# A change to a kernel

A Trainium2 kernel in raw Bass. Each change is traced through the code before it is run; then its result is given, and at the end why.

## The inputs

From the reference program:

~~~python
kernel_name = 'mk_audio_tower_d1_tok_audfeat512_r4_2c1d9d'
~~~

The reference program's inputs, by name, type and shape:

~~~text
x: float32 [8, 32, 750]
L0_tok_W_ve: float32 [128, 32]
L0_tok_b_ve: float32 [128]
L0_tok_W_lin: float32 [128, 128]
L0_tok_b_lin: float32 [128]
L0_attn_gamma: float32 [128]
L0_attn_w_qkv: float32 [128, 1536]
L0_attn_temperature: float32 [8, 1, 1]
L0_attn_w_out: float32 [512, 128]
L0_ffn_Wr: float32 [128, 8]
L0_ffn_br: float32 [8]
L0_ffn_W1: float32 [8, 128, 512]
L0_ffn_b1: float32 [8, 512]
L0_ffn_W2: float32 [8, 512, 128]
L0_ffn_b2: float32 [8, 128]
~~~

## The kernel

This version passes the check below. Parts that the changes do not touch are left out, as marked.

~~~python
from contextlib import ExitStack
import concourse.bass as bass
from concourse import mybir
ALU = mybir.AluOpType
ACT = mybir.ActivationFunctionType
AX = mybir.AxisListType.X
F32 = mybir.dt.float32
F16 = mybir.dt.float16
BF16 = mybir.dt.bfloat16
I32 = mybir.dt.int32
U32 = mybir.dt.uint32
B, C, T, D = 8, 32, 750, 128
H, DH = 8, 64
HD = H * DH
HP = H // 2
E, F = 8, 512
FC = F // D
KA = C + 1
KS = 64 + KA
NT, TOK = 6, 125
NTOK = B * T
# ... lines 22 to 28 left out
TILE = 256
BLK = TILE // 128
NTILES = (2 * NTOK + E * (TILE - 1)) // TILE
REGION = NTOK + TILE
SPARE = NTILES - 2 * NTOK // TILE + 1
ROWS = E * REGION + SPARE * TILE
TAIL = 6
# ... lines 36 to 46 stand in the diff
    ("sim", 1), ("scatter", 3), ("clamp", 1), ("roots", 1), ("scores", 1), ("exps", 1), ("probs", 1),
]
SCHEDULE = [(name, s - lag) for s in range(B + 3) for name, lag in STAGES if 0 <= s - lag < B]
def emitted_before(name, b, other):
    at = SCHEDULE.index((name, b))
    return sum(n == other for n, _ in SCHEDULE[:at])
def audio_tower(nc, x, w_ve, b_ve, w_lin, b_lin, gamma, w_qkv, temperature, w_out,
                w_r, b_r, w1, b1, w2, b2, out, rows, parts, dbg=None):
    with ExitStack() as ctx:
        def sb(name, shape, dt=F32):
            return ctx.enter_context(nc.sbuf_tensor(name, shape, dt))
        def pb(name, shape, dt=F32):
            return ctx.enter_context(nc.psum_tensor(name, shape, dt))
        def sem(name):
            return ctx.enter_context(nc.semaphore(name))
# ... lines 62 to 67 left out
        wg_sb = sb("wg_sb", [D, 3 * HD])
# ... lines 69 to 71 left out
        wr_sb = sb("wr_sb", [D, E])
        br_sb = sb("br_sb", [128, E])
# ... lines 74 to 80 stand in the diff
        wlinT = sb("wlinT", [D, D])
        wc1T = sb("wc1T", [D, KA])
# ... lines 83 to 90 left out
        big = sb("big", [128, 8, NT * D])
# ... lines 92 to 94 left out
        SR = sb("SR", [KS, B, T])
        R = sb("R", [KS, 2, NC2])
# ... lines 97 to 115 left out
        rho2 = sb("rho2", [TOK, 3, NT])
        h2 = sb("h2", [TOK, B * NT, D])
        x2 = sb("x2", [TOK, 2, NT, D])
# ... lines 119 to 131 left out
        xrow = sb("xrow", [TOK, 2, NT, ROWF])
        xrow16 = xrow[:, :, :, :].bitcast(F16)
        wraw = sb("wraw", [128, 2, WCH])
        w1h = sb("w1h", [128, E * F], F16)
# ... lines 136 to 142 stand in the diff
        tindex = sb("tindex", [128, NTILES])
        cnt = sb("cnt", [128, E])
# ... lines 145 to 147 left out
        past, past2 = (u_sb[:, i, 0:NTILES * E].rearrange("p (t e) -> p t e", e=E) for i in range(2))
        et = sb("et", [128, NTILES])
        et8 = sb("et8", [128, NTILES])
# ... lines 151 to 169 stand in the diff
        ps_norm = pb("ps_norm", [128, 512])
        ps_sim = pb("ps_sim", [128, 512])
        ps_tok2 = pb("ps_tok2", [128, 2, 512])
        GRAM = ps_tok[0:KA, 2 * KA * NT:2 * KA * NT + KA]
        TOKS = ps_tok[0:TOK, 0:2 * KA * NT].rearrange("p (j k) -> p j k", k=2 * KA)
        PT = ps_small[:, 0:KA]
# ... lines 176 to 179 left out
        NK = ps_norm[:, 0:HP * DH]
        SIM = ps_sim[:, 0:HP * DH]
        UNION = ps_qk[:, 0, :]
        TOK2 = ps_tok2[0:TOK, :, 0:3 * NC2].rearrange("p a (j n) -> p a j n", n=NC2)
        XPS = [ps_tok[:, :].bitcast(F16), ps_small[:, :].bitcast(F16)]
# ... lines 185 to 191 stand in the diff
        spares = sem("spares")
# ... lines 193 to 199 stand in the diff
        h_high = sem("h_high")
        h_low = sem("h_low")
# ... lines 202 to 208 stand in the diff
        load = {n: sem(f"load_{n}") for n in (
            "x0", "x1", "wlin", "wve", "bve", "blin", "gamma", "wqkv", "temp", "wout", "wr", "br")}
        consts = sem("consts")
# ... lines 212 to 234 left out
        weigh3 = sem("weigh3")
        rank_read = sem("rank_read")
        def chained(semaphore):
            count = [0]
            def step(eng, ins):
                count[0] += 1
                ins.then_inc(semaphore, 1)
                eng.wait_ge(semaphore, count[0])
            return step
# ... lines 244 to 254 stand in the diff
        def _(sp):
            for g in range(2):
# ... lines 257 to 264 left out
            sp.dma_start(temp_sb[:, :], temperature.rearrange("h a b -> (a b) h").to_broadcast((128, H))).then_inc(load["temp"], 16)
            sp.dma_start(wout_sb[:, :, :], w_out.rearrange("(p r) n -> r p n", r=128)).then_inc(load["wout"], 16)
            sp.dma_start(br_sb[:, :], b_r.rearrange("(a e) -> a e", a=1).to_broadcast((128, E))).then_inc(load["br"], 16)
            w1v = w1.rearrange("e d f -> d e f")
            w2v = w2.rearrange("e (c p) n -> p e c n", p=128)
# ... lines 270 to 287 stand in the diff
                         ).then_inc(spares, 16)
            sp.wait_ge(table_ready, 2)
            for e in range(E):
                first = sp.value_load(pads[0:1, e:e + 1], min_val=0, max_val=E * REGION - TILE)
                sp.dma_start(rows[bass.ds(first, TILE), :].rearrange("(p r) n -> p (r n)", r=BLK),
                             zrow[:, :]).then_inc(padded, 16)
            for i in range(2):
# ... lines 295 to 314 stand in the diff
                if s < B:
                    if s >= 4:
# ... lines 317 to 338 left out
        def _(pool):
            step = chained(ch_pool)
            made = [0]
            def const(ins):
                made[0] += 1
                ins.then_inc(consts, 1)
                pool.wait_ge(consts, made[0])
            const(pool.memset(ones[:, :], 1.0))
            const(pool.memset(ones16[:, :], 1.0))
            const(pool.memset(onesb[:, :], 1.0))
            const(pool.memset(decay[:, :], DECAY))
            const(pool.memset(lift[:, 0:1], UP_TOKEN / 2 * LN2))
# ... lines 351 to 360 stand in the diff
            const(pool.iota(ksteps[:, :], [[TILE, KT]], base=0, channel_multiplier=0,
                            allow_small_or_imprecise_dtypes=True))
            const(pool.iota(tindex[:, :], [[1, NTILES]], base=0, channel_multiplier=0,
                            allow_small_or_imprecise_dtypes=True))
            const(pool.iota(em8[:, :], [[1, E]], base=-E, channel_multiplier=0,
                      allow_small_or_imprecise_dtypes=True))
            const(pool.iota(ebase[:, :], [[REGION, E]], base=0, channel_multiplier=0,
# ... lines 368 to 394 stand in the diff
                                   ALU.subtract).then_inc(done["split_lo"], 1)
                pool.wait_ge(done["split_lo"], b + 1)
                tail = xrow[:, b % 2, :, D + 4:D + 6]
                pool.tensor_copy(tail, dests[:, NT * b:NT * b + NT, :]).then_inc(tail_ready, 1)
            def scatter(b):
                pool.wait_ge(done["place"], b + 1)
                pool.wait_ge(done["split_lo"], b + 1)
                pool.wait_ge(tail_ready, b + 1)
                for c in range(2):
                    for j in range(NT):
                        pool.indirect_dma_start(
# ... lines 406 to 426 stand in the diff
            def copied(n, dst, src, scale=1.0):
                act.wait_ge(setup_ps, n + 1)
                act.activation(dst, src, ACT.Copy, scale=scale).then_inc(setup_sb, 1)
# ... lines 430 to 437 left out
            act.wait_ge(consts, 9)
            act.wait_ge(setup_ps, 5)
            act.activation(R[0:KA, 0, :], ps_tok[0:KA, 0:NC2], ACT.Copy).then_inc(setup_sb, 1)
            act.activation(R[0:KA, 1, :], ps_tok[0:KA, 0:NC2], ACT.Copy).then_inc(setup_sb, 1)
            copied(5, ik[:, KA:2 * KA], ps_small[0:KA, 0:KA], 1.0 / D)
# ... lines 443 to 457 stand in the diff
                    act.wait_ge(done["kappa"], b - 1)
                act.activation(sT[:, b % 2], TOKS[:, :, 0:KA], ACT.Copy).then_inc(done["copy_s"], 1)
            def root(dst, src, up):
                step(act, act.activation(dst, src, ACT.Ln, scale=2.0 ** up))
# ... lines 462 to 464 left out
            def rho(b):
                act.wait_ge(done["var"], b + 1)
                root(kap[:, 3, :], kap[:, 2, :], UP_TOKEN).then_inc(done["rho"], 1)
            def rho2_(b):
                act.wait_ge(done["var2"], b + 1)
                root(rho2[:, 2, :], rho2[:, 1, :], 0).then_inc(done["rho2"], 1)
            def roots(b):
# ... lines 472 to 475 left out
            def copy_gram(b):
# ... lines 477 to 480 left out
            def copy_turn(b):
# ... lines 482 to 484 left out
            def copy_k(b):
# ... lines 486 to 490 left out
            def exps(b):
# ... lines 492 to 510 left out
            def square(b):
# ... lines 512 to 514 left out
                act.activation(sq_sb[:, :, :].rearrange("p (a j) n -> p a j n", a=2), TOK2[:, :, :, 0:D],
                               ACT.Square).then_inc(done["square"], 1)
            def split_hi(b):
# ... lines 518 to 520 left out
                act.activation(xrow16[:, b % 2, :, 0:D], x2[:, b % 2], ACT.Copy).then_inc(done["split_hi"], 1)
                act.wait_ge(lg_ready, b + 1)
# ... lines 523 to 554 stand in the diff
            for g in range(2):
                step(dve, dve.memset(diff[:, g, 0:1], 0.0))
                dve.wait_ge(load[f"x{g}"], 16)
                step(dve, dve.tensor_tensor(diff[:, g, 1:T], x_sb[:, g, 1:T], x_sb[:, g, 0:T - 1], ALU.subtract))
                step(dve, dve.tensor_scalar(rl0[:, g:g + 1], diff[:, g, T - 1:T], 10.0, None, ALU.mult))
                dve.wait_ge(consts, 9)
                dve.tensor_tensor_scan(lr[:, g, :], decay[:, :], diff[:, g, :], 0.0, ALU.mult,
                                       ALU.add).then_inc(scans, 1)
                dve.tensor_tensor_scan(rl[:, g, ::-1], decay[:, :], diff[:, g, ::-1], rl0[:, g:g + 1],
                                       ALU.mult, ALU.add).then_inc(scans, 1)
                if g == 0:
# ... lines 566 to 572 stand in the diff
                    dve.wait_ge(load["gamma"], 16)
                    dve.wait_ge(load["wqkv"], 16)
                    dve.tensor_scalar(wg_sb[:, :], wqkv_sb[:, :], gamma_sb[:, :], None, ALU.mult).then_inc(setup_dve, 1)
                    dve.wait_ge(load["blin"], 16)
                    dve.wait_ge(setup_sb, 2)
                    dve.tensor_tensor(wc1T[:, C:KA], wc1T[:, C:KA], blin_sb[:, :], ALU.add).then_inc(setup_dve, 1)
            def var(b):
                dve.wait_ge(done["copy_s"], b + 1)
                if b >= 1:
                    dve.wait_ge(done["kappa"], b)
                dve.tensor_tensor(quad[:, :, :], TOKS[:, :, KA:2 * KA], sT[:, b % 2], ALU.mult).then_inc(quad_read, 1)
                dve.wait_ge(quad_read, b + 1)
                step(dve, dve.tensor_reduce(kap[:, 0, :], quad[:, :, :], AX, ALU.add))
                step(dve, dve.tensor_scalar(kap[:, 1, :], kap[:, 0, :], EPS, TINY2 / D, ALU.add, ALU.mult))
                dve.tensor_tensor(kap[:, 2, :], kap[:, 0, :], kap[:, 1, :], ALU.max).then_inc(done["var"], 1)
# ... lines 588 to 591 left out
            def kappa(b):
# ... lines 593 to 599 left out
            def prods(b):
# ... lines 601 to 608 left out
            def clamp(b):
# ... lines 610 to 612 left out
            def scores(b):
# ... lines 614 to 616 left out
                wide = lambda a: a.rearrange("p (h e) -> p h e", e=1).to_broadcast((128, HP, DH))
# ... lines 618 to 628 left out
                dve.tensor_tensor(z3, z3, wide(zm[:, :]), ALU.subtract).then_inc(done["scores"], 1)
            def probs(b):
# ... lines 631 to 640 left out
            def var2(b):
                dve.wait_ge(done["square"], b + 1)
                wide = lambda a, n: a.rearrange("p (a j k) -> p a j k", a=2, k=1).to_broadcast((TOK, 2, 3, n))
                four = lambda t: t.rearrange("p (a j) n -> p a j n", a=2)
# ... lines 645 to 647 left out
                dve.tensor_reduce(rho2[:, 0, :], sq_sb[:, :, :], AX, ALU.add).then_inc(h2_read, 1)
                dve.wait_ge(h2_read, b + 1)
                dve.tensor_scalar(rho2[:, 1, :], rho2[:, 0, :], 1.0 / D, EPS, ALU.mult,
                                  ALU.add).then_inc(done["var2"], 1)
            def norm2(b):
                wide = lambda a, n: a.rearrange("p (a j k) -> p a j k", a=2, k=1).to_broadcast((TOK, 2, 3, n))
                four = lambda t: t.rearrange("p (a j) n -> p a j n", a=2)
                dve.wait_ge(done["rho2"], b + 1)
# ... lines 656 to 662 stand in the diff
                dve.tensor_tensor(four(lg[:, b % 2]), TOK2[:, :, :, D + 1:NC2], wide(rho2[:, 2, :], E),
                                  ALU.mult).then_inc(done["norm2"], 1)
                dve.wait_ge(done["norm2"], b + 1)
# ... lines 666 to 673 left out
            def top2(b):
                l, o, tail = lg[:, b % 2], oh[:, b % 2], xrow[:, b % 2, :, D:ROWF]
                wide = lambda a: a.to_broadcast((TOK, NT, E))
# ... lines 677 to 691 left out
                dve.tensor_tensor(mask[:, b % 2], o[:, 0], o[:, 1], ALU.add).then_inc(done["top2"], 1)
# ... lines 693 to 702 left out
            def place(b):
                dve.wait_ge(done["rank"], b + 1)
                base = ebase[0:TOK, :].rearrange("p (j e) -> p j e", j=1).to_broadcast((TOK, NT, E))
                dve.tensor_tensor(rk[:, :, :], RANK, base, ALU.add).then_inc(rank_read, 1)
                dve.wait_ge(rank_read, b + 1)
                for c in range(2):
                    step(dve, dve.tensor_tensor(rk2[:, c], oh[:, b % 2, c], rk[:, :, :], ALU.mult))
                step(dve, dve.tensor_reduce(posf[:, :, :], rk2[:, :, :, :], AX, ALU.add))
                if b >= 2:
                    dve.wait_ge(sent[b % 2], 16 * 2 * NT * (b // 2))
                dve.wait_ge(weighed, b + 1)
                dve.tensor_copy(pos[:, b % 2], posf[:, :, :]).then_inc(done["place"], 1)
            here = dict(var=var, kappa=kappa, prods=prods, clamp=clamp, var2=var2, scores=scores, probs=probs, norm2=norm2, top2=top2, place=place)
            for name, b in SCHEDULE:
                if name in here:
                    here[name](b)
            dve.wait_ge(count_ps, 1)
            mid = lambda a, n: a.rearrange("p (e k) -> p e k", k=1).to_broadcast((128, a.shape[1], n))
            last = lambda a, n: a.rearrange("p (e k) -> p e k", e=1).to_broadcast((128, n, a.shape[1]))
# ... lines 722 to 725 left out
            dve.tensor_copy(pads[:, :], padf[:, :]).then_inc(table_ready, 1)
# ... lines 727 to 730 left out
            step(dve, dve.tensor_reduce(cstart[:, :], past2[:, :, :], AX, ALU.add))
            step(dve, dve.tensor_tensor(cstart[:, :], tindex[:, :], cstart[:, :], ALU.subtract))
            step(dve, dve.tensor_scalar(rowf[:, :], et[:, :], float(REGION), None, ALU.mult))
# ... lines 734 to 748 stand in the diff
                for q in range(2):
# ... lines 750 to 782 stand in the diff
                h = h2[:, NT * b:NT * b + NT, :].rearrange("p j n -> p (j n)")
                step(dve, dve.tensor_tensor(y1, y1, y2, ALU.add))
                dve.tensor_tensor(y1, y1, h, ALU.add).then_inc(summed, 1)
        @block.tensor
# ... lines 787 to 793 stand in the diff
            pe.wait_ge(setup_dve, 4)
            made(pe.matmul(ps_qk[:, 1, 0:KA], lhsT=wlinT[:, :], rhs=vext[:, :], start=True, stop=True))
# ... lines 796 to 804 left out
            for p in range(HP):
                last = pe.matmul(ps_tok2[:, 0, KA * p:KA * p + KA], lhsT=wg_sb[:, 2 * HD + 128 * p:2 * HD + 128 * p + 128],
# ... lines 807 to 810 left out
            def tokens(b):
# ... lines 812 to 816 left out
                for j in range(NT):
                    last = pe.matmul(TOKS[:, j, :], lhsT=SR[0:KA, b, TOK * j:TOK * j + TOK], rhs=ik[:, :],
                                     start=True, stop=True)
                last.then_inc(done["tokens"], 1)
            def gram(b):
                pe.wait_ge(done["kappa"], b + 1)
                for j in range(NT):
                    last = pe.matmul(GRAM, lhsT=spT[:, b % 2, j, :], rhs=spT[:, b % 2, j, :],
                                     start=(j == 0), stop=(j == NT - 1))
                last.then_inc(done["gram"], 1)
            def turn(b):
# ... lines 828 to 832 left out
                for j in range(NT):
                    last = pe.transpose(ps_tok2[0:KA, j // 3, TOK * (j % 3):TOK * (j % 3) + TOK],
# ... lines 835 to 868 left out
            def union(b):
# ... lines 870 to 873 left out
                for p in range(HP):
                    last = pe.matmul(UNION[:, D * p:D * p + D], lhsT=attn[:, b % 2, p, :], rhs=wout_sb[:, p, :],
# ... lines 876 to 884 left out
            def pt(b):
                pe.wait_ge(done["copy_u"], b + 1)
                bank_small("pt", b)
                for p in range(HP):
                    last = pe.matmul(PT, lhsT=u_sb[:, b % 2, D * p:D * p + D], rhs=vT[:, p, :],
# ... lines 890 to 894 left out
            def tokens2(b):
# ... lines 896 to 900 left out
                for j in range(NT):
                    last = pe.matmul(TOK2[:, j // 3, j % 3, :], lhsT=SR[:, b, TOK * j:TOK * j + TOK], rhs=R[:, b % 2, :],
# ... lines 903 to 916 left out
            here = dict(tokens=tokens, gram=gram, turn=turn, qk=qk, norms=norms, sim=sim, union=union, pt=pt,
                        px=px, tokens2=tokens2, rank=rank)
            for name, b in SCHEDULE:
                if name in here:
                    here[name](b)
            pe.wait_ge(counted, B)
            pe.wait_ge(rank_read, B)
# ... lines 924 to 986 stand in the diff
def kernel(**inputs):
    import numpy as _np
# ... lines 989 to 998 left out
    rows = nc.dram_tensor("rows", (ROWS, ROWF), F32).ap()
    parts = nc.dram_tensor("parts", (2 * NTOK, D), F32).ap()
# ... lines 1001 to 1003 left out
~~~

## The check

Each version is built for the chip and then run in the instruction-level simulator with its race detector on. The run must end, and the outputs must be finite and agree with the reference within bounds. A version can fail by a data race, a semaphore race, a deadlock, NaN or inf, wrong values, a read of memory that it has not written, or a refusal by the build. The simulator fills memory that was never written with NaN and refuses most reads of bytes that still belong to an earlier tile.

## Change 1, to the kernel above

~~~diff
--- before.py
+++ after.py
@@ -36,11 +36,13 @@
 ROWF = D + TAIL
 KT = NTOK // TILE + 1
 FAR = float(1 << 14)
+XB = 4
 WCH = 1024
 WS = 16.0
-CHUNKS = [(k, n) for k in ("w1", "w2", "b1") for n in range(E * F // WCH)] + [("b2", 0)]
+CHUNKS = [(k, n) for k in ("w1", "w2") for n in range(E * F // WCH)] + [("b2", 0)]
+CHUNK_STEP = 3
 STAGES = [
-    ("tokens2", 3), ("tokens", 0), ("square", 3), ("copy_s", 0), ("var2", 3), ("var", 0), ("rho2", 3),
+    ("split_w", 0), ("tokens2", 3), ("tokens", 0), ("square", 3), ("copy_s", 0), ("var2", 3), ("var", 0), ("rho2", 3),
     ("rho", 0), ("union", 2), ("copy_u", 2), ("norm2", 3), ("kappa", 0), ("split_hi", 3), ("gram", 0),
     ("copy_gram", 0), ("pt", 2), ("copy_pt", 2), ("top2", 3), ("turn", 0), ("copy_turn", 0), ("split_lo", 3),
     ("px", 2), ("copy_px", 2), ("qk", 1), ("copy_k", 1), ("rank", 3), ("prods", 1), ("place", 3), ("norms", 1),
@@ -74,7 +76,7 @@
         ident = sb("ident", [128, 128])
         ident16 = sb("ident16", [128, 128], F16)
         ones = sb("ones", [128, 128])
-        ones16 = sb("ones16", [128, TILE], F16)
+        ones16 = sb("ones16", [128, 128], F16)
         tri = sb("tri", [128, 128], BF16)
         onesb = sb("onesb", [128, 128], BF16)
         cmat = sb("cmat", [D, NC2])
@@ -136,7 +138,7 @@
         w1l = sb("w1l", [128, E * F], F16)
         w2h = sb("w2h", [128, E * F], F16)
         w2l = sb("w2l", [128, E * F], F16)
-        b1h = sb("b1h", [128, E * F], F16)
+        w1row = sb("w1row", [128, 2, WCH])
         b2h = sb("b2h", [64, E * D], F16)
         zrow = sb("zrow", [128, BLK * ROWF])
         ksteps = sb("ksteps", [128, KT])
@@ -151,19 +153,21 @@
         cstart = sb("cstart", [128, NTILES])
         rowf = sb("rowf", [128, NTILES])
         padf = sb("padf", [128, E])
-        table = sb("table", [128, NTILES, 4], I32)
+        table = sb("table", [128, NTILES, 2], I32)
         pads = sb("pads", [128, E], I32)
-        xin = sb("xin", [128, 2, BLK, ROWF])
-        xin16 = xin[:, :, :, :].bitcast(F16)
+        flat = big[:, :, :].rearrange("p a n -> p (a n)")
+        xin_flat, ysb_flat = flat[:, 0:XB * BLK * ROWF], flat[:, 4 * NT * D:4 * NT * D + XB * BLK * D]
+        xin = xin_flat.rearrange("p (u r n) -> p u r n", u=XB, r=BLK)
+        xin16 = xin_flat.bitcast(F16).rearrange("p (u r n) -> p u r n", u=XB, r=BLK)
+        ysb = ysb_flat.rearrange("p (u r n) -> p u r n", u=XB, r=BLK)
         over1, over2 = wqkv_sb[:, :].bitcast(F16), wg_sb[:, :].bitcast(F16)
         hhi = over1[:, 0:4 * 512].rearrange("p (u f n) -> p u f n", u=2, f=FC)
         xT = over1[:, 4 * 512:6 * 512].rearrange("p (u s n) -> p u s n", u=2, s=2)
         hlo = over2[:, 0:4 * 512].rearrange("p (u f n) -> p u f n", u=2, f=FC)
-        ysb = wg_sb[:, 1024:1536].rearrange("p (u r n) -> p u r n", u=2, r=BLK)
         mine = sb("mine", [128, 2, BLK, 2])
         both = sb("both", [128, 2, BLK, 2, 2])
-        cwd = sb("cwd", [128, 2, BLK, 2])
-        dst = sb("dst", [128, 2, BLK], U32)
+        cwd = sb("cwd", [128, XB, BLK, 2])
+        dst = sb("dst", [128, XB, BLK], U32)
         ps_tok = pb("ps_tok", [128, 512])
         ps_small = pb("ps_small", [128, 512])
         ps_qk = pb("ps_qk", [128, 2, 512])
@@ -185,7 +189,7 @@
         HPS = [ps_qk[:, :, :].rearrange("p a n -> p (a n)"), ps_tok2[:, :, :].rearrange("p a n -> p (a n)")]
         YPS = [ps_norm[:, 0:BLK * D], ps_sim[:, 0:BLK * D]]
         wload = [sem("wload0"), sem("wload1")]
-        wscaled = sem("wscaled")
+        wshifted = sem("wshifted")
         whigh = sem("whigh")
         wlow = sem("wlow")
         zeroed = sem("zeroed")
@@ -193,7 +197,7 @@
         padded = sem("padded")
         count_ps = sem("count_ps")
         table_ready = sem("table_ready")
-        x_in = [sem("x_in0"), sem("x_in1")]
+        x_in = [sem(f"x_in{i}") for i in range(XB)]
         x_ps = sem("x_ps")
         x_sbuf = sem("x_sbuf")
         h_ps = sem("h_ps")
@@ -202,7 +206,7 @@
         y_ps = sem("y_ps")
         y_sbuf = sem("y_sbuf")
         weights = sem("weights")
-        y_sent = [sem("y_sent0"), sem("y_sent1")]
+        y_sent = [sem(f"y_sent{i}") for i in range(XB)]
         y_in = [sem(f"y_in{i}") for i in range(4)]
         summed = sem("summed")
         stored = [sem(f"stored{i}") for i in range(4)]
@@ -244,11 +248,26 @@
         def split_of(kind, n):
             at = slice(WCH * n, WCH * n + WCH)
             if kind == "w1":
-                return w1h[:, at], w1l[:, at], slice(0, 128)
+                return w1h[:, at], w1l[:, at]
             if kind == "w2":
-                return w2h[:, at], w2l[:, at], slice(0, 128)
-            to = b1h if kind == "b1" else b2h
-            return to[0:1, at], to[32:33, at], None
+                return w2h[:, at], w2l[:, at]
+            return b2h[0:1, :], b2h[32:33, :]
+        def loads_before(k):
+            return sum(3 if kind == "w1" else 2 for j, (kind, _) in enumerate(CHUNKS[:k + 1]) if j % 2 == k % 2)
+        def over_tiles(eng, body, first, end):
+            at = min(-(-max(first, 1) // XB) * XB, end)
+            for t in range(first, at):
+                body(t, t // XB, t % XB)
+            loops = (at // XB, end // XB)
+            if loops[0] < loops[1]:
+                with eng.Fori(*loops) as i:
+                    for v in range(XB):
+                        body(XB * i + v, i, v)
+                at = XB * loops[1]
+            for t in range(at, end):
+                body(t, t // XB, t % XB)
+        def since(t, n):
+            return not isinstance(t, int) or t >= n
         block = ctx.enter_context(nc.Block())
         SETUP = ["wlinT", "wc1T", "cr", "aT", "ax", "kk", "q", "k", "v"]
         @block.sync
@@ -270,18 +289,21 @@
             for k, (kind, n) in enumerate(CHUNKS):
                 if k >= 2:
                     sp.wait_ge(wlow, k - 1)
-                raw = wraw[:, k % 2, :]
+                raw, row = wraw[:, k % 2, :], w1row[1:128, k % 2, :]
                 if kind == "w1":
-                    for i in range(2):
-                        sp.dma_start(raw[:, F * i:F * i + F], w1v[:, 2 * n + i, :]).then_inc(wload[k % 2], 16)
+                    at = slice(2 * n, 2 * n + 2)
+                    sp.dma_start(raw[1:128, :].rearrange("p (e f) -> p e f", e=2), w1v[1:D, at, :]).then_inc(wload[k % 2], 16)
+                    sp.dma_start(raw[0:1, :].rearrange("p (e f) -> p e f", e=2),
+                                 b1[at].rearrange("(a e) f -> a e f", a=1)).then_inc(wload[k % 2], 16)
+                    sp.dma_start(row.rearrange("p (e f) -> p e f", e=2),
+                                 w1v[0:1, at, :].to_broadcast((D - 1, 2, F))).then_inc(wload[k % 2], 16)
                 elif kind == "w2":
                     for i in range(2):
                         sp.dma_start(raw[:, F * i:F * i + F].rearrange("p (c n) -> p c n", n=D),
                                      w2v[:, 2 * n + i]).then_inc(wload[k % 2], 16)
                 else:
-                    src = (b1 if kind == "b1" else b2).rearrange("(a e) f -> a (e f)", a=1)[:, WCH * n:WCH * n + WCH]
                     for r in (0, 32):
-                        sp.dma_start(raw[r:r + 1, :], src).then_inc(wload[k % 2], 16)
+                        sp.dma_start(raw[r:r + 1, :], b2.rearrange("(a e) f -> a (e f)", a=1)).then_inc(wload[k % 2], 16)
             sp.wait_ge(zeroed, 3)
             sp.dma_start(rows[E * REGION:ROWS, :].rearrange("(s p r) n -> p s (r n)", p=128, r=BLK),
                          zrow[:, :].rearrange("p (a n) -> p a n", a=1).to_broadcast((128, SPARE, BLK * ROWF))
@@ -295,20 +317,18 @@
                 sp.wait_ge(sent[i], 16 * NT * B)
             sp.wait_ge(spares, 16)
             sp.wait_ge(padded, 16 * E)
-            def load_tile(t, u, reused=True):
-                if reused:
-                    sp.wait_ge(x_ps, t - 1)
-                    sp.wait_ge(weights, t - 1)
+            def load_tile(t, i, v):
+                if since(t, XB):
+                    sp.wait_ge(x_ps, t - XB + 1)
+                    sp.wait_ge(weights, t - XB + 1)
                 first = sp.value_load(table[0:1, bass.ds(t, 1), 0:1], min_val=0, max_val=ROWS - TILE)
-                sp.dma_start(xin[:, u].rearrange("p r n -> p (r n)"),
-                             rows[bass.ds(first, TILE), :].rearrange("(p r) n -> p (r n)", r=BLK)).then_inc(x_in[u], 16)
-            for u in range(2):
-                load_tile(u, u, False)
-            with sp.Fori(1, NTILES // 2) as i:
-                for u in range(2):
-                    load_tile(2 * i + u, u)
-            for i in range(2):
-                sp.wait_ge(y_sent[i], 16 * BLK * NTILES // 2)
+                sp.dma_start(xin[:, v].rearrange("p r n -> p (r n)"),
+                             rows[bass.ds(first, TILE), :].rearrange("(p r) n -> p (r n)", r=BLK)).then_inc(x_in[v], 16)
+            for t in range(XB):
+                load_tile(t, 0, t)
+            over_tiles(sp, load_tile, XB, NTILES)
+            for v in range(XB):
+                sp.wait_ge(y_sent[v], 16 * BLK * ((NTILES - v + XB - 1) // XB))
             pv = parts.rearrange("(c b j p) n -> p c b j n", c=2, b=B, p=TOK)
             ov = out.rearrange("b (j p) n -> p b j n", p=TOK)
             for s in range(B + 2):
@@ -351,10 +371,11 @@
             const(pool.memset(lift[:, 1:2], UP_HEAD / 2 * LN2))
             const(pool.memset(attn[:, :, :, :], 0.0))
             const(pool.memset(msum[:, 0, :], 0.0))
+            const(pool.memset(x2[:, :, :, 0:1], 1.0))
             const(pool.memset(R[32:64, :, :], 0.0))
             const(pool.affine_select(out=ident[:, :], in_=ones[:, :], compare_op=ALU.is_equal, fill=0.0,
                                base=0, pattern=[[-1, 128]], channel_multiplier=1))
-            const(pool.affine_select(out=ident16[:, :], in_=ones16[:, 0:128], compare_op=ALU.is_equal, fill=0.0,
+            const(pool.affine_select(out=ident16[:, :], in_=ones16[:, :], compare_op=ALU.is_equal, fill=0.0,
                                base=0, pattern=[[-1, 128]], channel_multiplier=1))
             const(pool.affine_select(out=tri[:, :], in_=onesb[:, :], compare_op=ALU.is_gt, fill=0.0,
                                base=0, pattern=[[1, 128]], channel_multiplier=-1))
@@ -368,27 +389,31 @@
                       allow_small_or_imprecise_dtypes=True))
             const(pool.iota(dests[:, :, :], [[TOK, B * NT], [NTOK, 2]], base=-int(FAR), channel_multiplier=1,
                       allow_small_or_imprecise_dtypes=True))
-            step(pool, pool.memset(SR[32:64, :, :], 0.0))
-            step(pool, pool.memset(SR[32:33, :, :], 1.0))
-            pool.memset(zrow[:, :], 0.0).then_inc(zeroed, 1)
-            pool.wait_ge(zeroed, 1)
-            pool.memset(b1h[:, :], 0.0).then_inc(zeroed, 1)
-            pool.wait_ge(zeroed, 2)
-            pool.memset(b2h[:, :], 0.0).then_inc(zeroed, 1)
-            pool.wait_ge(zeroed, 3)
+            for b in range(B):
+                step(pool, pool.memset(SR[32:64, b, :], 1.0))
             for b in range(B):
                 g, i = b // GB, b % GB
                 pool.wait_ge(scans, 2 * g + 2)
                 pool.tensor_tensor(SR[0:C, b, :], lr[C * i:C * i + C, g, :], rl[C * i:C * i + C, g, :],
                                    ALU.add).then_inc(smooth, 1)
                 pool.wait_ge(smooth, b + 1)
-            for k, (kind, n) in enumerate(CHUNKS):
-                pool.wait_ge(whigh, k + 1)
-                high, low, r = split_of(kind, n)
-                if kind[0] == "b":
-                    high, r = low, slice(32, 33)
-                pool.tensor_tensor(low, wraw[r, k % 2, :], high, ALU.subtract).then_inc(wlow, 1)
-                pool.wait_ge(wlow, k + 1)
+            for n, area in enumerate((w1row[0:1, :, :], b2h[:, :], zrow[:, :])):
+                pool.memset(area, 0.0).then_inc(zeroed, 1)
+                pool.wait_ge(zeroed, n + 1)
+            def split_w(s):
+                for k in range(CHUNK_STEP * s, min(CHUNK_STEP * (s + 1), len(CHUNKS))):
+                    kind, n = CHUNKS[k]
+                    if kind == "w1":
+                        pool.wait_ge(wload[k % 2], 16 * loads_before(k))
+                        pool.tensor_tensor(wraw[:, k % 2, :], wraw[:, k % 2, :], w1row[:, k % 2, :],
+                                           ALU.subtract).then_inc(wshifted, 1)
+                        pool.wait_ge(wshifted, n + 1)
+                    pool.wait_ge(whigh, k + 1)
+                    high, low = split_of(kind, n)
+                    r = slice(32, 33) if kind == "b2" else slice(0, 128)
+                    pool.scalar_tensor_tensor(low, wraw[r, k % 2, :], WS * WS if kind == "b2" else WS,
+                                              low if kind == "b2" else high, ALU.mult, ALU.subtract).then_inc(wlow, 1)
+                    pool.wait_ge(wlow, k + 1)
             def split_lo(b):
                 pool.wait_ge(done["split_hi"], b + 1)
                 pool.tensor_tensor(xrow16[:, b % 2, :, D:2 * D], x2[:, b % 2], xrow16[:, b % 2, :, 0:D],
@@ -406,21 +431,21 @@
                             rows, bass.IndirectOffsetOnAxis(ap=pos[:, b % 2, c, j:j + 1], axis=0),
                             xrow[:, b % 2, j, :], None).then_inc(sent[b % 2], 16)
             for name, b in SCHEDULE:
-                if name == "split_lo":
+                if name == "split_w":
+                    split_w(b)
+                elif name == "split_lo":
                     split_lo(b)
                 elif name == "scatter":
                     scatter(b)
-            def send(t, u):
+            bound = pool.alloc_register("bound")
+            def send(t, i, v):
                 pool.wait_ge(y_sbuf, t + 1)
-                pool.wait_ge(table_ready, 2)
+                pool.reg_alu(bound, pool.to_reg(t + 2 * NTOK), 2 * NTOK - 1, op=ALU.min)
                 for r in range(BLK):
                     pool.indirect_dma_start(
-                        parts, bass.IndirectOffsetOnAxis(ap=dst[:, u, r:r + 1], axis=0), ysb[:, u, r, :], None,
-                        bounds_check=bound, oob_is_err=False).then_inc(y_sent[u], 16)
-            bound = pool.to_reg(2 * NTOK - 1)
-            with pool.Fori(0, NTILES // 2) as i:
-                for u in range(2):
-                    send(2 * i + u, u)
+                        parts, bass.IndirectOffsetOnAxis(ap=dst[:, v, r:r + 1], axis=0), ysb[:, v, r, :], None,
+                        bounds_check=bound, oob_is_err=False).then_inc(y_sent[v], 16)
+            over_tiles(pool, send, 0, NTILES)
         @block.scalar
         def _(act):
             step = chained(ch_act)
@@ -443,15 +468,19 @@
             copied(6, qk_w[:, 0:HD], ps_qk[0:KA, 0, :])
             copied(7, qk_w[:, HD:2 * HD], ps_qk[0:KA, 1, :])
             copied(8, vT[:, :, :], ps_tok2[:, 0, 0:HP * KA].rearrange("p (h k) -> p h k", k=KA))
-            act.wait_ge(zeroed, 3)
-            for k, (kind, n) in enumerate(CHUNKS):
-                act.wait_ge(wload[k % 2], 32 * (k // 2 + 1))
-                high, low, r = split_of(kind, n)
-                for r, to in ([(r, high)] if r else [(slice(0, 1), high), (slice(32, 33), low)]):
-                    step(act, act.activation(wraw[r, k % 2, :], wraw[r, k % 2, :], ACT.Copy,
-                                             scale=WS * WS if kind == "b2" else WS))
-                    last = act.activation(to, wraw[r, k % 2, :], ACT.Copy)
-                last.then_inc(whigh, 1)
+            def split_w(s):
+                for k in range(CHUNK_STEP * s, min(CHUNK_STEP * (s + 1), len(CHUNKS))):
+                    kind, n = CHUNKS[k]
+                    high, low = split_of(kind, n)
+                    if kind == "w1":
+                        act.wait_ge(wshifted, n + 1)
+                    act.wait_ge(wload[k % 2], 16 * loads_before(k))
+                    if kind == "b2":
+                        act.wait_ge(zeroed, 2)
+                        act.activation(high, wraw[0:1, k % 2, :], ACT.Copy, scale=WS * WS)
+                        act.activation(low, wraw[32:33, k % 2, :], ACT.Copy, scale=WS * WS).then_inc(whigh, 1)
+                    else:
+                        act.activation(high, wraw[:, k % 2, :], ACT.Copy, scale=WS).then_inc(whigh, 1)
             def copy_s(b):
                 act.wait_ge(done["tokens"], b + 1)
                 if b >= 2:
@@ -523,32 +552,29 @@
                 if b >= 2:
                     act.wait_ge(done["top2"], b - 1)
                 act.activation(exl[:, b % 2], lg[:, b % 2], ACT.Exp).then_inc(done["split_hi_exp"], 1)
-            here = dict(copy_s=copy_s, rho=rho, rho2=rho2_, roots=roots, copy_gram=copy_gram, copy_turn=copy_turn, copy_k=copy_k, exps=exps,
+            here = dict(split_w=split_w, copy_s=copy_s, rho=rho, rho2=rho2_, roots=roots, copy_gram=copy_gram, copy_turn=copy_turn, copy_k=copy_k, exps=exps,
                         copy_u=copy_u, copy_pt=copy_pt, copy_px=copy_px, square=square, split_hi=split_hi)
             for name, b in SCHEDULE:
                 if name in here:
                     here[name](b)
-            def copy_x(t, u, reused=True):
+            def copy_x(t, u):
                 act.wait_ge(x_ps, t + 1)
-                if reused:
+                if since(t, 2):
                     act.wait_ge(h_ps, t - 1)
                 act.activation(xT[:, u].rearrange("p s n -> p (s n)"), XPS[u][:, 0:2 * TILE], ACT.Copy).then_inc(x_sbuf, 1)
-            def high(t, u, reused=True):
+            def high(t, u):
                 act.wait_ge(h_ps, t + 1)
-                if reused:
+                if since(t, 2):
                     act.wait_ge(y_ps, t - 1)
                 act.activation(hhi[:, u].rearrange("p f n -> p (f n)"), HPS[u], ACT.Relu).then_inc(h_high, 1)
-            for u in range(2):
-                copy_x(u, u, False)
-            for u in range(2):
-                high(u, u, False)
-                copy_x(u + 2, u)
-            with act.Fori(1, NTILES // 2 - 1) as i:
-                for u in range(2):
-                    high(2 * i + u, u)
-                    copy_x(2 * i + u + 2, u)
-            for u in range(2):
-                high(NTILES - 2 + u, u)
+            copy_x(0, 0)
+            copy_x(1, 1)
+            def tile(t, i, v):
+                high(t, v % 2)
+                copy_x(t + 2, v % 2)
+            over_tiles(act, tile, 0, NTILES - 2)
+            for t in range(NTILES - 2, NTILES):
+                high(t, t % 2)
         @block.vector
         def _(dve):
             step = chained(ch_dve)
@@ -566,7 +592,7 @@
                     dve.wait_ge(load["wve"], 16)
                     dve.wait_ge(load["bve"], 16)
                     dve.tensor_scalar(vext[:, 0:C], wve_sb[:, :], 0.05, None, ALU.mult).then_inc(setup_dve, 1)
-                    dve.wait_ge(consts, 12)
+                    dve.wait_ge(consts, 13)
                     dve.tensor_scalar(cmat[:, 0:D], ident[:, :], 1.0 / D, None, ALU.subtract).then_inc(setup_dve, 1)
                     dve.tensor_scalar(cmat[:, D:D + 1], ones[:, 0:1], 1.0 / D, None, ALU.mult).then_inc(setup_dve, 1)
                     dve.tensor_copy(ik[:, 0:KA], ident[0:KA, 0:KA]).then_inc(setup_dve, 1)
@@ -656,7 +682,7 @@
                 polish(rho2[:, 2, :], rho2[:, 1, :], rho2[:, 0, :])
                 if b >= 2:
                     dve.wait_ge(done["split_lo"], b - 1)
-                dve.tensor_tensor(four(x2[:, b % 2]), TOK2[:, :, :, 0:D], wide(rho2[:, 2, :], D),
+                dve.tensor_tensor(four(x2[:, b % 2])[:, :, :, 1:D], TOK2[:, :, :, 1:D], wide(rho2[:, 2, :], D - 1),
                                   ALU.mult).then_inc(x2_ready, 1)
                 if b >= 2:
                     dve.wait_ge(done["split_hi_exp"], b - 1)
@@ -734,15 +760,14 @@
             step(dve, dve.scalar_tensor_tensor(rowf[:, :], cstart[:, :], float(TILE), rowf[:, :], ALU.mult, ALU.add))
             step(dve, dve.tensor_scalar(et8[:, :], et[:, :], float(E), None, ALU.subtract))
             step(dve, dve.tensor_copy(table[:, :, 0], rowf[:, :]))
-            step(dve, dve.tensor_scalar(rowf[:, :], et[:, :], float(E - 1), float(F), ALU.min, ALU.mult))
-            step(dve, dve.tensor_copy(table[:, :, 1], rowf[:, :]))
             step(dve, dve.tensor_scalar(rowf[:, :], et[:, :], float(E - 1), float(D), ALU.min, ALU.mult))
-            dve.tensor_copy(table[:, :, 2], rowf[:, :]).then_inc(table_ready, 1)
-            def weigh(t, i, u, reused=True):
-                dve.wait_ge(x_in[u], 16 * i + 16)
-                if reused:
-                    dve.wait_ge(y_sent[u], 16 * BLK * i)
-                tail = xin[:, u, :, D:ROWF]
+            dve.tensor_copy(table[:, :, 1], rowf[:, :]).then_inc(table_ready, 1)
+            def weigh(t, i, v):
+                u = v % 2
+                dve.wait_ge(x_in[v], 16 * i + 16)
+                if since(t, XB):
+                    dve.wait_ge(y_sent[v], 16 * BLK * i)
+                tail = xin[:, v, :, D:ROWF]
                 dve.tensor_scalar(mine[:, u], tail[:, :, 0:2], et8[:, bass.ds(t, 1)], None,
                                   ALU.is_equal).then_inc(weigh1, 1)
                 dve.wait_ge(weigh1, t + 1)
@@ -750,33 +775,30 @@
                     ins = dve.tensor_tensor(both[:, u, :, q], tail[:, :, 2 + 2 * q:4 + 2 * q], mine[:, u], ALU.mult)
                 ins.then_inc(weigh2, 1)
                 dve.wait_ge(weigh2, t + 1)
-                dve.tensor_reduce(cwd[:, u], both[:, u], AX, ALU.add).then_inc(weigh3, 1)
+                dve.tensor_reduce(cwd[:, v], both[:, u], AX, ALU.add).then_inc(weigh3, 1)
                 dve.wait_ge(weigh3, t + 1)
-                dve.tensor_scalar(dst[:, u], cwd[:, u, :, 1], FAR, None, ALU.add).then_inc(weights, 1)
-            def low(t, u, reused=True):
+                dve.tensor_scalar(dst[:, v], cwd[:, v, :, 1], FAR, None, ALU.add).then_inc(weights, 1)
+            def low(t, u):
                 dve.wait_ge(h_high, t + 1)
-                if reused:
+                if since(t, 2):
                     dve.wait_ge(y_ps, t - 1)
                 dve.scalar_tensor_tensor(hlo[:, u].rearrange("p f n -> p (f n)"), HPS[u], 0.0,
                                          hhi[:, u].rearrange("p f n -> p (f n)"), ALU.max,
                                          ALU.subtract).then_inc(h_low, 1)
-            def scale_y(t, u):
+            def scale_y(t, u, v):
                 dve.wait_ge(y_ps, t + 1)
-                dve.tensor_tensor(ysb[:, u], YPS[u].rearrange("p (r n) -> p r n", n=D),
-                                  cwd[:, u, :, 0:1].to_broadcast((128, BLK, D)), ALU.mult).then_inc(y_sbuf, 1)
-            weigh(0, 0, 0, False)
-            low(0, 0, False)
-            weigh(1, 0, 1, False)
-            low(1, 1, False)
-            scale_y(0, 0)
-            with dve.Fori(1, NTILES // 2) as i:
-                weigh(2 * i, i, 0)
-                low(2 * i, 0)
-                scale_y(2 * i - 1, 1)
-                weigh(2 * i + 1, i, 1)
-                low(2 * i + 1, 1)
-                scale_y(2 * i, 0)
-            scale_y(NTILES - 1, 1)
+                dve.tensor_tensor(ysb[:, v], YPS[u].rearrange("p (r n) -> p r n", n=D),
+                                  cwd[:, v, :, 0:1].to_broadcast((128, BLK, D)), ALU.mult).then_inc(y_sbuf, 1)
+            def tile(t, i, v):
+                low(t, v % 2)
+                if since(t, 1):
+                    scale_y(t - 1, (v + 1) % 2, (v - 1) % XB)
+                weigh(t + 1, i + (v + 1) // XB, (v + 1) % XB)
+            weigh(0, 0, 0)
+            over_tiles(dve, tile, 0, NTILES - 1)
+            low(NTILES - 1, (NTILES - 1) % 2)
+            for t in range(NTILES - 2, NTILES):
+                scale_y(t, t % 2, t % XB)
             for b in range(B):
                 dve.wait_ge(y_in[b % 4], 32 * (b // 4 + 1))
                 y1, y2 = big[0:TOK, 2 * (b % 4), :], big[0:TOK, 2 * (b % 4) + 1, :]
@@ -787,7 +809,7 @@
         def _(pe):
             def made(ins):
                 ins.then_inc(setup_ps, 1)
-            pe.wait_ge(consts, 17)
+            pe.wait_ge(consts, 18)
             pe.wait_ge(load["wlin"], 16)
             made(pe.transpose(ps_qk[:, 0, 0:D], wlin_sb[:, :], ident[:, :]))
             pe.wait_ge(setup_sb, 1)
@@ -924,63 +946,54 @@
             pe.matmul(COUNT, lhsT=onesb[0:TOK, :], rhs=msum[:, B, :], start=True, stop=True).then_inc(count_ps, 1)
             pe.wait_ge(table_ready, 2)
             pe.wait_ge(wlow, len(CHUNKS))
-            def turn_x(t, i, u, reused=True):
-                pe.wait_ge(x_in[u], 16 * i + 16)
-                if reused:
+            def turn_x(t, i, v):
+                u = v % 2
+                pe.wait_ge(x_in[v], 16 * i + 16)
+                if since(t, 2):
                     pe.wait_ge(x_sbuf, t - 1)
                 for s in range(2):
                     for r in range(BLK):
                         last = pe.transpose(XPS[u][:, TILE * s + 128 * r:TILE * s + 128 * r + 128],
-                                            xin16[:, u, r, D * s:D * s + D], ident16[:, :])
+                                            xin16[:, v, r, D * s:D * s + D], ident16[:, :])
                 last.then_inc(x_ps, 1)
-            def hidden(t, u, reused=True):
-                at = pe.value_load(table[0:1, bass.ds(t, 1), 1:2], min_val=0, max_val=(E - 1) * F)
+            def hidden(t, u):
+                at = pe.value_load(table[0:1, bass.ds(t, 1), 1:2], min_val=0, max_val=(E - 1) * D)
                 pe.wait_ge(x_sbuf, t + 1)
-                if reused:
+                if since(t, 2):
                     pe.wait_ge(h_low, t - 1)
                 for f in range(FC):
                     to = HPS[u][:, TILE * f:TILE * f + TILE]
-                    cols = bass.ds(at + 128 * f, 128)
+                    cols = bass.ds(at * FC + 128 * f, 128)
                     pe.matmul(to, lhsT=w1h[:, cols], rhs=xT[:, u, 0, :], start=True, stop=False)
                     pe.matmul(to, lhsT=w1h[:, cols], rhs=xT[:, u, 1, :], start=False, stop=False)
-                    pe.matmul(to, lhsT=w1l[:, cols], rhs=xT[:, u, 0, :], start=False, stop=False)
-                    last = pe.matmul(to, lhsT=b1h[:, cols], rhs=ones16[:, :], start=False, stop=True)
+                    last = pe.matmul(to, lhsT=w1l[:, cols], rhs=xT[:, u, 0, :], start=False, stop=True)
                 last.then_inc(h_ps, 1)
-            def result(t, u, reused=True):
-                at = pe.value_load(table[0:1, bass.ds(t, 1), 1:2], min_val=0, max_val=(E - 1) * F)
-                at2 = pe.value_load(table[0:1, bass.ds(t, 1), 2:3], min_val=0, max_val=(E - 1) * D)
+            def result(t, u):
+                at = pe.value_load(table[0:1, bass.ds(t, 1), 1:2], min_val=0, max_val=(E - 1) * D)
                 pe.wait_ge(h_low, t + 1)
-                if reused:
+                if since(t, 2):
                     pe.wait_ge(y_sbuf, t - 1)
                 for r in range(BLK):
                     to = YPS[u][:, D * r:D * r + D]
                     for f in range(FC):
-                        cols = bass.ds(at + 128 * f, 128)
+                        cols = bass.ds(at * FC + 128 * f, 128)
                         hi, lo = (h[:, u, f, 128 * r:128 * r + 128] for h in (hhi, hlo))
                         pe.matmul(to, lhsT=hi, rhs=w2h[:, cols], start=(f == 0), stop=False)
                         pe.matmul(to, lhsT=hi, rhs=w2l[:, cols], start=False, stop=False)
                         pe.matmul(to, lhsT=lo, rhs=w2h[:, cols], start=False, stop=False)
-                    last = pe.matmul(to, lhsT=ones16[0:64, 0:128], rhs=b2h[:, bass.ds(at2, D)], start=False, stop=True)
+                    last = pe.matmul(to, lhsT=ones16[0:64, 0:128], rhs=b2h[:, bass.ds(at, D)], start=False, stop=True)
                 last.then_inc(y_ps, 1)
-            turn_x(0, 0, 0, False)
-            hidden(0, 0, False)
-            turn_x(1, 0, 1, False)
-            hidden(1, 1, False)
-            turn_x(2, 1, 0)
-            result(0, 0, False)
-            hidden(2, 0)
-            turn_x(3, 1, 1)
-            result(1, 1, False)
-            with pe.Fori(1, NTILES // 2 - 1) as i:
-                hidden(2 * i + 1, 1)
-                turn_x(2 * i + 2, i + 1, 0)
-                result(2 * i, 0)
-                hidden(2 * i + 2, 0)
-                turn_x(2 * i + 3, i + 1, 1)
-                result(2 * i + 1, 1)
-            hidden(NTILES - 1, 1)
-            result(NTILES - 2, 0)
-            result(NTILES - 1, 1)
+            turn_x(0, 0, 0)
+            turn_x(1, 0, 1)
+            hidden(0, 0)
+            def tile(t, i, v):
+                turn_x(t + 2, i + (v + 2) // XB, (v + 2) % XB)
+                hidden(t + 1, (v + 1) % 2)
+                result(t, v % 2)
+            over_tiles(pe, tile, 0, NTILES - 2)
+            hidden(NTILES - 1, (NTILES - 1) % 2)
+            result(NTILES - 2, NTILES % 2)
+            result(NTILES - 1, (NTILES - 1) % 2)
 _INS = ["x", "L0_tok_W_ve", "L0_tok_b_ve", "L0_tok_W_lin", "L0_tok_b_lin", "L0_attn_gamma", "L0_attn_w_qkv",
         "L0_attn_temperature", "L0_attn_w_out", "L0_ffn_Wr", "L0_ffn_br", "L0_ffn_W1", "L0_ffn_b1",
         "L0_ffn_W2", "L0_ffn_b2"]
~~~

### Trace

1. Diff in order.
- Constants: `XB = 4`, b1 leaves `CHUNKS`, `CHUNK_STEP = 3`, new stage `split_w`.
- Buffers: `ones16` halves, `b1h` becomes `w1row`, `table` has 2 columns, `xin` and `ysb` move into `big`, `cwd`/`dst` get 4 slots.
- Semaphores: `wshifted`; 4 each of `x_in` and `y_sent`.
- Helpers: `split_of`, `loads_before`, `over_tiles`, `since`.
- sync: three DMAs per w1 chunk, 4-slot loads, new final waits.
- gpsimd: memset of `x2` column 0 added to consts, `SR[32:64]` all 1.0, zeroing later, `split_w`, `bound` remade in `send`.
- scalar: `split_w`, new tile loop.
- vector: consts 13, `x2` written from column 1, 4-slot `weigh`/`scale_y`.
- tensor: consts 18, b1 matmul gone, new loop.

2. Sizes. NTOK=6000, NTILES=14040//256=54, ROWF=134. `CHUNKS` has 4+4+1=9 entries, done in stages s=0,1,2. SBUF: `w1row` is 8192 bytes per partition and `b1h` was 8192; the old `xin` (2144 bytes) is gone. The total shrinks.

3. Do the load counts match? `loads_before` gives, for k=0,2,4,6,8: 3,6,8,10,12; for k=1,3,5,7: 3,6,8,10. The DMAs issued are 3 per w1, 2 per w2, 2 for b2. Chunk k is loaded after `wlow >= k-1`, so chunk k-2 is finished. The Trainium skill's DMA page warns that two in-flight DMAs on one semaphore spoil intermediate values; here each wait is for the full sum of everything issued on that slot, so it holds.

4. Is each byte of a w1 chunk written before the subtraction? `raw[1:128]` gets w1 rows 1..127, `raw[0:1]` gets b1, `w1row[1:128]` gets w1 row 0 repeated, and `w1row[0:1]` is zeroed by gpsimd, which waits `zeroed` before `split_w(0)`. The DMA and the memset use different partitions. scalar waits `wshifted >= n+1`, then writes high; gpsimd waits `whigh >= k+1`, writes low, raises `wlow`. For k=0, 3 and 8 no wait points backwards. For b2, `high` is row 0 and `low` row 32; both are written after `zeroed >= 2` (`b2h` memset). gpsimd then forms 256*b2 minus the fp16 value in the same element position, in place, all in SBUF. The scratch row is unscaled and the factor is in the instruction, so the scale is applied once.

5. Is the arithmetic the same? `cmat` is ident minus 1/D, so TOK2 columns 0..127 sum to zero over D. Then x_0*w_0 + sum x_d*w_d equals the sum over d>=1 of x_d*(w_d - w_0). Row 0 of the transposed x is 1.0 high and 1-1=0 low, and row 0 of w1 holds 16*b1 as high plus low. The old product had 16*b1 from `ones16`. Equal. Zero rows lose b1, but their weight is 0 and `dst` is FAR=16384, beyond the bound. The logits and squares are taken from TOK2, not `x2`, in the printed lines; lines 666-673 are left out.

6. Consts count: ones, ones16, onesb, decay, lift, lift, attn, msum, x2, R, ident, ident16, tri = 13, and ksteps, tindex, em8, ebase, dests = 18. vector waits 13, tensor 18. But scalar keeps `act.wait_ge(consts, 9)`, and R moved from 9th to 10th. Can `R[0:KA]` (partition 32 included) race with the memset of `R[32:64]`? The next line is `act.wait_ge(setup_ps, 5)`; setup_ps is raised only by tensor instructions issued after `pe.wait_ge(consts, 18)`. The R memset has therefore completed. The scan needs only `decay`, 4th. Closed by that chain.

7. `SR[33:64]` now holds 1.0 where it held 0. `tokens` reads only `SR[0:KA]`. `tokens2` reads all rows against R, whose rows 33..63 were set to 0.0 in both slots. The product is zero. The SR memsets are stepped before the `smooth` writes on gpsimd.

8. `x2` column 0: vector writes columns 1:D with a 127-wide broadcast, matching shapes. scalar reads column 0 in `split_hi`; the memset is the 9th const, which scalar itself waited for. gpsimd waited on its own memset.

9. Aliasing in `big` (6144 columns). `xin` takes 0..1071, `ysb` takes 3072..4095; they are disjoint. The lines defining views of `big` are left out. The first load follows `table_ready >= 2`, which vector raises after all stages. The final reuse follows `y_sent[v] >= 32*n` with n=14,14,13,13, sum 54. Tile 53 was sent after `y_sbuf >= 54`, which follows every `weigh` and every `turn_x`, so all readers of `xin` are finished.

10. `over_tiles` by hand. first=0: `-(-1//4)*4` = 4, peeled 0..3, loop i=1..12 covers 4..51, then a tail up to end. end=52 leaves no tail, 53 leaves tile 52, 54 leaves 52 and 53. sync with first=4: at=4, loop 4..51, tail 52, 53 with i=13.

11. Slot reuse. Load t waits `x_ps >= t-3` and `weights >= t-3`: t=4 needs 1, i.e. tile 0 consumed; t=53 needs 50, tile 49. `weigh(t)` waits `y_sent[v] >= 32*i`: t=4, 32; t=53 (i=13, v=1), 416 = 13 earlier tiles on slot 1. That protects `ysb`, `cwd` and `dst`. `mine`/`both` stay at 2 slots; weigh3 of t-2 was waited on. In vector's `tile`, v=0 scales slot 3, parity 1, and v=3 weighs slot 0 with i+1: right.

12. Deadlock? tensor: turn 0, turn 1, hidden 0, then turn t+2, hidden t+1, result t. scalar: copy 0, copy 1, then high t, copy t+2. vector: weigh 0, then low t, scale t-1, weigh t+1. At t=0: turn 2 needs x_sbuf 1; hidden 1 needs x_sbuf 2; result 0 needs low 0, high 0, hidden 0, all earlier. At t=20: turn 22 needs x_sbuf 21, from copy 20 in scalar's tile 18; hidden 21 needs copy 21, in scalar's tile 19 after high 19, and low 19; result 20 needs scale 18. Vector's weigh 21 needs tile 17 sent, scaled in vector's tile 18. Tail: turn_x has reached 53 at t=51, then hidden 53, result 52 (parity 0), result 53; scalar ends with high 52, 53; vector with low 53, scale 52, 53. No cycle.

13. PSUM: HPS[u] is written after `h_low >= t-1`; vector reads it only after `h_high`, so the two readers do not meet in a bank, as the Trainium skill's PSUM page requires. YPS[u] waits `y_sbuf >= t-1`.

14. Table: column 1 is min(et,7)*128; `at * FC` is e*512, top end 3584+512=4096. b2h uses `at` directly, top 1024. `bound` is min(t+12000, 11999)=11999 for every t. The removed `table_ready` wait in `send` is covered by `y_sbuf`. The operand form of `reg_alu` and gpsimd's `scalar_tensor_tensor` cannot be tested from the printed lines; the Trainium skill does not say.

15. Weighing: no fault follows. The riskiest access is scalar's write to `R[0:KA]` behind a consts wait that now falls one short; `pe.wait_ge(consts, 18)` before every setup_ps increment closes it. What remains is build acceptance of the new gpsimd forms. The forecast is a pass.

Verdict before the run: it passes the check (chance of passing: 83 in 100).

### Result

The version was refused by the build.

~~~text
ValueError: I-541: Engine Pool is invalid for TensorScalarPtr instruction. Must be DVE. A scalar_tensor_tensor runs only on the Vector engine (DVE), and the compiler refuses the program. Use nc.vector.scalar_tensor_tensor
  line 1014, in kernel: audio_tower(nc, *args, out, rows, parts)
  line 358, in audio_tower: @block.gpsimd
  line 435, in _: split_w(b)
  line 414, in split_w: pool.scalar_tensor_tensor(low, wraw[r, k % 2, :], WS * WS if kind == "b2" else WS,
~~~

## Trying a fix

I-541 says that engine Pool may not issue the TensorScalarPtr instruction; file lines 435 and 414 lead from `split_w(b)` to `pool.scalar_tensor_tensor`. The change set this off: earlier, scalar multiplied `wraw` in place and gpsimd formed `wraw - high` with `tensor_tensor`. Now scalar applies `WS` only on the way into `high`, `wraw` stays unscaled, and gpsimd must multiply and subtract in one instruction. A repair must give gpsimd a scaled `wraw` and a plain subtraction. Scalar can supply it between `wshifted` and `whigh`, with the form that already passed. For b2 only row 32 needs it, by `WS * WS`, since row 0 is never subtracted. A multiplication on gpsimd might meet the same refusal. The other printed `scalar_tensor_tensor` calls are on the Vector engine and may stay.

~~~diff
--- before.py
+++ after.py
@@ -412,6 +412,6 @@
                     high, low = split_of(kind, n)
                     r = slice(32, 33) if kind == "b2" else slice(0, 128)
-                    pool.scalar_tensor_tensor(low, wraw[r, k % 2, :], WS * WS if kind == "b2" else WS,
-                                              low if kind == "b2" else high, ALU.mult, ALU.subtract).then_inc(wlow, 1)
+                    pool.tensor_tensor(low, wraw[r, k % 2, :], low if kind == "b2" else high,
+                                       ALU.subtract).then_inc(wlow, 1)
                     pool.wait_ge(wlow, k + 1)
             def split_lo(b):
@@ -479,7 +479,9 @@
                         act.wait_ge(zeroed, 2)
                         act.activation(high, wraw[0:1, k % 2, :], ACT.Copy, scale=WS * WS)
-                        act.activation(low, wraw[32:33, k % 2, :], ACT.Copy, scale=WS * WS).then_inc(whigh, 1)
+                        step(act, act.activation(wraw[32:33, k % 2, :], wraw[32:33, k % 2, :], ACT.Copy, scale=WS * WS))
+                        act.activation(low, wraw[32:33, k % 2, :], ACT.Copy).then_inc(whigh, 1)
                     else:
-                        act.activation(high, wraw[:, k % 2, :], ACT.Copy, scale=WS).then_inc(whigh, 1)
+                        step(act, act.activation(wraw[:, k % 2, :], wraw[:, k % 2, :], ACT.Copy, scale=WS))
+                        act.activation(high, wraw[:, k % 2, :], ACT.Copy).then_inc(whigh, 1)
             def copy_s(b):
                 act.wait_ge(done["tokens"], b + 1)
~~~

Scalar scales once, after `wload` and, for w1, `wshifted`; `step` orders the in-place write before the rounded copy, and `whigh` orders both before gpsimd's subtraction. `wlow` still guards the reload two chunks later. No buffer is added, and `whigh` and `wlow` still rise once per chunk. The main risk is a second refusal hidden behind the first, above all `reg_alu` with a register operand in `send`, or the new loops, so the chance stays moderate. Chance of passing: 70 in 100.

The patched version passed the check.

The run confirms that the refusal is gone and that `reg_alu` and the loops are accepted; the patched version was not run on a chip. The patch cures the fault. It gives up the fused scaling: scalar issues nine more instructions, one for each chunk. One reading is too narrow: "scalar applies `WS` only on the way into `high`". For b2 it applied `WS * WS`, into `high` and `low`. The sentence "A repair must give gpsimd a scaled `wraw` and a plain subtraction" says too much: the message itself names another way, to issue the same instruction on the Vector engine. No other printed place needs mending.

## Why change 1 failed

The rule that decides the case comes from the build's message: a `scalar_tensor_tensor` is accepted only on the Vector engine. The choice of engine is enough for the refusal; operands, counts and order of events play no part in it. Before the change these lines were protected because gpsimd's share of the split was a plain `tensor_tensor` with `ALU.subtract`, on data that scalar had already scaled.

On a chip. The build refuses this version, so no program exists and nothing reaches a chip.

The trace in hindsight. Step 14 met the right instruction and left it open: "gpsimd's `scalar_tensor_tensor` cannot be tested from the printed lines". Step 15 said that build acceptance of the new gpsimd forms remained, yet named the `R[0:KA]` write as the riskiest access and forecast a pass. The open question carried too little weight.

Step 4 had passed the instruction earlier. It followed `whigh` and `wlow` and noted "all in SBUF", which tests the memory and not whether the engine has the instruction. Step 1 named gpsimd's new split code only as "`split_w`" and left out the swap of opcode.

The printed code gave a warning, though no proof: every other printed `scalar_tensor_tensor` is issued by `dve`. The load totals, the consts counts 13 and 18, the slot wait of 416 and the 54 tiles recount correctly, and the patched version passed with all of them unchanged.

To carry over. When a change gives an engine a different instruction, as when a scale is folded into a subtraction on gpsimd, check that the engine may issue it, separately from its operands and semaphores. `scalar_tensor_tensor` is accepted only on the Vector engine.
